# A change to a kernel

A Trainium2 kernel in raw Bass. Each change is traced through the code before it is run; then its result is given, and at the end why.

## The kernel

This version passes the check below. Parts that the changes do not touch are left out, as marked.

~~~python
import numpy as np
import concourse.bass as bass
from concourse import mybir
from contextlib import ExitStack
F32 = mybir.dt.float32
F16 = mybir.dt.float16
ALU = mybir.AluOpType
ACT = mybir.ActivationFunctionType
AX = mybir.AxisListType
# ... lines 10 to 16 stand in the diff
HT = H // 128
QK = 64
EPS = 1e-5
W_SCALE = 64.0
WK_SCALE = 256.0
W3_SCALE = 16.0
CNT_SCALE = 128.0
class Parts:
    pass
def upto(g, per, k):
    return g * per + k
def xcols(g):
    return bass.ds(g * (GP * D), GP * D)
def gcols(g, j):
    return bass.ds(g * (GP * D) + j * D, D)
# ... lines 32 to 38 stand in the diff
        step(pair * 2, 0, lambda k: True)
        step(pair * 2 + 1, 1, lambda k: True)
    for g in range(G - 2, G + lag):
        step(g, g % 2, lambda k, g=g: 0 <= g + k < G)
def is_first(g):
    return isinstance(g, int) and g == 0
def over_layers(eng, programs, unrolled=False):
    before, drain = None, 0
    for step, lead, lag in programs:
        first = 4 if lag else 2
        for g in range(-2, first):
# ... lines 50 to 53 left out
        if not unrolled:
            with eng.Fori(first // 2, G // 2 - 1) as pair:
                step(pair * 2, 0, lambda k: True)
                step(pair * 2 + 1, 1, lambda k: True)
        for g in range(first if unrolled else G - 2, G):
            step(g, g % 2, lambda k, g=g: 0 <= g + k < G)
        before, drain = step, lag
    for g in range(G, G + drain):
        before(g, g % 2, lambda k, g=g: g + k < G)
def reused(g, back=2):
    return not isinstance(g, int) or g >= back
# ... lines 65 to 68 left out
def build(nc, x, adj, W1, b1, gamma, beta, W2, b2, W_qk, W_v, Wv, bv, aw, ab, Wk, bk, w3, a3, out):
    ctx = ExitStack()
    with ctx:
        def sb(name, shape, dt=F32):
            return ctx.enter_context(nc.sbuf_tensor(name, shape, dt))
        def halves(name, shape):
            return [sb(f"{name}_{s}", shape, F16) for s in ("hi", "lo")]
        K = Parts()
        K.bank = [ctx.enter_context(nc.psum_tensor(f"bank{i}", [128, 512], F32)) for i in range(8)]
        K.x = sb("x_resident", [128, GRAPHS * D])
        K.at = sb("adjT_resident", [128, GRAPHS * N])
        K.asum = sb("adj_row_sums", [128, GRAPHS])
        K.ident = sb("ident", [128, 128])
        K.ident16 = sb("ident16", [128, 128], F16)
        K.ones = sb("ones", [128, 128])
        K.ones16 = sb("ones16", [128, 128], F16)
        K.minus_half = sb("minus_half", [128, GP])
        K.w1 = halves("W1T", [128, DT, H])
        K.w2 = halves("W2T", [128, HT, D + 1])
        K.qkv = halves("qkvT", [128, DT, 2 * QK + D])
        K.wk = halves("Wk", [128, DT, 3 * D + 2])
        K.w3 = halves("w3", [128, DT, D + 1])
        K.b1 = sb("b1_col", [128, HT])
        K.w2beta = sb("W2beta_rows", [128, D])
        K.edge_bias = sb("edge_bias", [128, 1])
        K.b2row = sb("b2_parts", [128, D], F16)
        K.bkrow = sb("bk_parts", [128, D], F16)
        K.xd = x.rearrange("g n d -> n g d")
        K.ad = adj.rearrange("g n e -> n g e")
        K.od = out.rearrange("g n d -> n g d")
        K.adjn = [sb(f"adj{p}", [128, GP, N]) for p in range(2)]
        K.adj_in, K.x_in, K.xst_in = ([ctx.enter_context(nc.semaphore(f"{name}{p}")) for p in range(2)]
                                      for name in ("adj_in", "x_in", "xst_in"))
        with ExitStack() as staged:
            K.xst = [staged.enter_context(nc.sbuf_tensor(f"x_staged{p}", [128, GP, D], F32)) for p in range(2)]
            weights = setup(nc, K, staged, W1, b1, gamma, beta, W2, b2, W_qk, W_v, Wv, bv, aw, ab, Wk, bk, w3, a3)
            layer0(nc, K, weights)
        graph_layers(nc, K)
def graph_layers(nc, K):
    with ExitStack() as ctx:
        K.F = front(nc, ctx)
        K.x_new, K.scores_after = {}, {}
# ... lines 111 to 114 left out
        with nc.Block() as block:
            @block.sync
            def _(sp):
                over_layers(sp, [sync(sp) for sync, _, _, _, _ in layers], unrolled=True)
                sp.wait_ge(K.stored, 16 * (G - 1 + GP))
            @block.tensor
            def _(pe):
                over_layers(pe, [tensor(pe) for _, tensor, _, _, _ in layers])
            @block.scalar
            def _(act):
                over_layers(act, [scalar(act) for _, _, scalar, _, _ in layers])
            @block.vector
            def _(dve):
                over_layers(dve, [vector(dve) for _, _, _, vector, _ in layers])
            @block.gpsimd
            def _(pool):
                over_layers(pool, [gpsimd(pool) for _, _, _, _, gpsimd in layers])
def setup(nc, K, ctx, W1, b1, gamma, beta, W2, b2, W_qk, W_v, Wv, bv, aw, ab, Wk, bk, w3, a3):
    def sb(name, shape, dt=F32):
# ... lines 134 to 140 stand in the diff
        assert at + cols <= end
        return tile[:, at:at + cols]
    w1n = staged("x", HT * D).rearrange("p (h d) -> p h d", h=HT)
    w2n = staged("x", DT * H).rearrange("p (d h) -> p d h", d=DT)
    w2g = staged("x", HT * D).rearrange("p (h d) -> p h d", h=HT)
    w2b = staged("x", HT * D).rearrange("p (h d) -> p h d", h=HT)
# ... lines 147 to 160 stand in the diff
    const = sem("const")
    wT_ps, fold_ps = map(sem, ("wT_ps", "fold_ps"))
    folding = sem("folding")
    w2g_ok, w2c_ok, w12_hi, mean_ok, qkv_hi = map(sem, ("w2g_ok", "w2c_ok", "w12_hi", "mean_ok", "qkv_hi"))
    w1_lo, w2_lo = sem("w1_lo"), sem("w2_lo")
    prod_ok, wk3_part, wk3_hi, bk_scaled, row_hi, row_lo = map(
# ... lines 167 to 173 stand in the diff
        (l2v, Wv.rearrange("(t p) o -> p t o", p=128)),
        (w3n, w3.rearrange("(t p) o -> p t o", p=128)),
        (awb, aw.rearrange("a b -> b a").to_broadcast([128, 2 * D])),
        (bvb, bv.rearrange("(a b) -> a b", a=1).to_broadcast([128, D])),
        (abb[:], ab.rearrange("(a b) -> a b", a=1).to_broadcast([128, 1])),
        (a3b, a3.rearrange("(a b) -> a b", a=1).to_broadcast([128, D])),
    ]
    rest_loaded = 16 * len(rest)
    rows = [(b2n[r:r + 1, :], b2.rearrange("(a b) -> a b", a=1)) for r in (0, 32)]
    rows += [(bkn[r:r + 1, :, :], bk.rearrange("(a k) b -> a k b", a=1)) for r in (0, 32)]
    def sync(sp):
# ... lines 185 to 187 left out
        load_x(K, sp, 0, 0)
        load_adj(K, sp, 1, 1)
        load_x(K, sp, 1, 1)
        for dst, src in rest:
            sp.dma_start(dst, src).then_inc(rest_in, 16)
    def constants(pool):
        for m in (K.ident, K.ident16):
            pool.memset(m[:], 0.0).then_inc(const, 1)
        pool.wait_ge(const, 2)
        for m in (K.ident, K.ident16):
            pool.affine_select(out=m[:], in_=m[:], compare_op=ALU.not_equal, fill=1.0, base=0,
                               pattern=[[-1, 128]], channel_multiplier=1).then_inc(const, 1)
        pool.memset(b2n, 0.0).then_inc(const, 1)
        pool.memset(bkn, 0.0).then_inc(const, 1)
        pool.memset(K.ones[:], 1.0).then_inc(const, 1)
        pool.memset(K.ones16[:], 1.0).then_inc(const, 1)
        pool.memset(K.minus_half[:], -0.5).then_inc(const, 1)
        pool.wait_ge(const, 9)
    def sum_rows(pool):
        pool.wait_ge(rows_in, 16 * len(rows))
# ... lines 208 to 218 stand in the diff
        for d in range(DT):
            for h in range(HT):
                m = pe.transpose(K.bank[4 + d][:, h * 128:(h + 1) * 128],
                                 w1n[:, h, d * 128:(d + 1) * 128], K.ident[:])
        m.then_inc(wT_ps, 1)
        for h in range(HT):
            for d in range(DT):
# ... lines 226 to 229 left out
    def fold(pe):
        pe.wait_ge(const, 9)
        pe.wait_ge(w2g_ok, 2)
        for h in range(HT):
            m = pe.matmul(K.bank[6][:, 0:D], K.ones[:], w2g[:, h, :], start=h == 0, stop=h == HT - 1)
        m.then_inc(fold_ps, 1)
        for h in range(HT):
            m = pe.matmul(K.bank[7][:, 0:D], K.ones[:], w2b[:, h, :], start=h == 0, stop=h == HT - 1)
        m.then_inc(fold_ps, 1)
    def turn_qkv(pe):
        pe.wait_ge(rest_in, rest_loaded)
        pe.wait_ge(K.hid_read[0], HT)
        pe.wait_ge(K.hid_read[1], HT)
        for d in range(DT):
            pe.transpose(K.bank[4 + d][:, D:D + 128], wqn[:, d * 128:(d + 1) * 128], K.ident[:])
# ... lines 245 to 248 left out
    def vectors(act):
        with nc.allow_non_contiguous_dma(reason="three short vectors, a value per partition"):
            for dst, src in ((gam, gamma), (bet, beta), (K.b1, b1)):
                act.dma_start(dst[:], src.rearrange("(t p) -> p t", p=128)).then_inc(vec_in, 16)
        act.wait_ge(const, 6)
        for dst, src in rows:
            act.dma_start(dst, src).then_inc(rows_in, 16)
    def high_w1(act):
        act.wait_ge(wT_ps, 1)
        for d in range(DT):
            act.activation(K.w1[0][:, d, :], K.bank[4 + d][:], ACT.Copy, scale=W_SCALE).then_inc(w12_hi, 1)
    def scale_w2(act):
        act.wait_ge(vec_in, 48)
        act.activation(gam_s[:], gam[:], ACT.Copy, scale=W_SCALE).then_inc(folding, 1)
        act.wait_ge(folding, 1)
        act.wait_ge(wT_ps, 2)
        for h in range(HT):
            src = K.bank[6 + h // 2][:, (h % 2) * D:(h % 2 + 1) * D]
            m = act.activation(w2g[:, h, :], src, ACT.Copy, scale=gam_s[:, h:h + 1])
        m.then_inc(w2g_ok, 1)
        for h in range(HT):
            src = K.bank[6 + h // 2][:, (h % 2) * D:(h % 2 + 1) * D]
            m = act.activation(w2b[:, h, :], src, ACT.Copy, scale=bet[:, h:h + 1])
        m.then_inc(w2g_ok, 1)
    def high_w2(act):
        act.wait_ge(w2c_ok, HT + 1)
        act.activation(K.w2[0][:], w2c, ACT.Copy).then_inc(w12_hi, 1)
    def high_qkv(act):
        act.wait_ge(wT_ps, 3)
        for d in range(DT):
            act.activation(K.qkv[0][:, d, :], K.bank[4 + d][:, 0:2 * QK + D], ACT.Copy,
                           scale=W_SCALE).then_inc(qkv_hi, 1)
    def high_rows(act):
        act.wait_ge(const, 11)
        act.activation(bks[:, 2, :], bks[:, 1, :], ACT.Copy, scale=WK_SCALE).then_inc(bk_scaled, 1)
# ... lines 284 to 302 stand in the diff
        for d in range(DT):
            dve.scalar_tensor_tensor(K.w1[1][:, d, :], K.bank[4 + d][:], W_SCALE, K.w1[0][:, d, :],
                                     ALU.mult, ALU.subtract).then_inc(w1_lo, 1)
    def centre_w2(dve):
        dve.wait_ge(fold_ps, 1)
        dve.tensor_scalar(mean, K.bank[6][:, 0:D], 1.0 / H, None, ALU.mult).then_inc(mean_ok, 1)
        dve.wait_ge(mean_ok, 1)
        for h in range(HT):
            dve.tensor_tensor(w2c[:, h, 0:D], w2g[:, h, :], mean, ALU.subtract).then_inc(w2c_ok, 1)
        dve.wait_ge(fold_ps, 2)
        dve.tensor_copy(K.w2beta[:], K.bank[7][:, 0:D]).then_inc(mean_ok, 1)
    def low_w2(dve):
        dve.wait_ge(w12_hi, DT + 1)
        dve.tensor_tensor(K.w2[1][:], w2c, K.w2[0][:], ALU.subtract).then_inc(w2_lo, 1)
    def low_qkv(dve):
        dve.wait_ge(qkv_hi, DT)
        for d in range(DT):
            dve.scalar_tensor_tensor(K.qkv[1][:, d, :], K.bank[4 + d][:, 0:2 * QK + D], W_SCALE,
                                     K.qkv[0][:, d, :], ALU.mult, ALU.subtract).then_inc(W.qkv_lo, 1)
    def low_rows(dve):
        low = slice(32, 33)
# ... lines 324 to 347 stand in the diff
        dve.wait_ge(folding, 5)
        dve.tensor_tensor(K.edge_bias[:], edge[:, 2:3], abb[:], ALU.add).then_inc(W.done, 1)
# ... lines 350 to 367 stand in the diff
    ctx = ExitStack()
    with ctx:
        def sb(name, shape, dt=F32):
            return ctx.enter_context(nc.sbuf_tensor(name, shape, dt))
        def sem(name):
            return ctx.enter_context(nc.semaphore(name))
        def halves(name, shape):
            return [sb(f"{name}_{s}", shape, F16) for s in ("hi", "lo")]
# ... lines 376 to 379 left out
        inc = [sb(f"incT{p}", [128, C], F16) for p in range(2)]
        wcol = halves("wcol", [128, GP])
        cnt, cnt1, rcnt = sb("cnt", [128, GP]), sb("cnt1", [128, GP]), sb("rcnt", [128, GP])
        rcs = halves("rcs", [128, GP])
        incb = [halves(f"incB{p}", [128, C]) for p in range(2)]
        dcl, drc, dpos, dinv = (sb(f"d{i}", [128, GP]) for i in range(4))
        dis = halves("dis", [128, GP])
        dbc = sb("dbc", [128, C])
        pf = [sb(f"P{p}", [128, C]) for p in range(2)]
# ... lines 389 to 395 stand in the diff
        adj_in, x_in, xst, xst_in = K.adj_in, K.x_in, K.xst, K.xst_in
        adjT_ps, adjT_sb, inc_ok, wcol_ok, small, incb_ok = map(
            sem, ("adjT_ps", "adjT_sb", "inc_ok", "wcol_ok", "small", "incb_ok"))
        deg_ps, gram_ps, dinv_ok, dbc_ps, dbc_sb, pf_ok = map(
            sem, ("deg_ps", "gram_ps", "dinv_ok", "dbc_ps", "dbc_sb", "pf_ok"))
        px_ps, px_hi, px_lo = map(sem, ("px_ps", "px_hi", "px_lo"))
        hid_ps, hf_ok, h_hi, h_sq, h_lo, hqs_ok = map(
            sem, ("hid_ps", "hf_ok", "h_hi", "h_sq", "h_lo", "hqs_ok"))
        z_ps, zf_ok, zvar_ok, zrs_ok, zn_ok = map(sem, ("z_ps", "zf_ok", "zvar_ok", "zrs_ok", "zn_ok"))
        y_ps = sem("y_ps")
        dchain = sem("dchain")
        K.hid_read = h_hi, hf_ok
        with nc.Block() as block:
# ... lines 409 to 421 stand in the diff
            @block.tensor
            def _(pe):
                def transpose_adj(g, p):
                    if is_first(g):
                        pe.wait_ge(W.const, 9)
                    pe.wait_ge(adj_in[p], 8 * (g - p) + 16)
                    if reused(g, 1):
                        pe.wait_ge(dbc_sb, upto(g - 1, 1, 1))
                    for j in range(GP):
                        m = pe.transpose(b_adj[:, j * N:(j + 1) * N], adjn[p][:, j, :], K.ident[:])
                    m.then_inc(adjT_ps, 1)
                def hidden(g, p, h):
                    if h == 0 and is_first(g):
                        pe.wait_ge(W.w1_lo, DT)
                    if h == 0 and isinstance(g, int) and g == 1:
                        pe.wait_ge(W.qkv_lo, DT)
# ... lines 438 to 440 left out
                    if h >= 2 or reused(g, 1):
                        pe.wait_ge(h_hi, upto(g, HT, h - 1))
                        pe.wait_ge(hf_ok, upto(g, HT, h - 1))
# ... lines 444 to 447 left out
                def gram(g, p):
# ... lines 449 to 451 left out
                    for j in range(GP):
                        c = slice(j * N, (j + 1) * N)
# ... lines 454 to 456 left out
                def degree(g, p):
# ... lines 458 to 460 left out
                    for j in range(GP):
                        c = slice(j * N, (j + 1) * N)
# ... lines 463 to 472 left out
                def mix_x(g, p, d):
                    if d == 0:
                        pe.wait_ge(xst_in[p], 8 * (g - p) + 16)
# ... lines 476 to 485 left out
                def project(g, j):
                    if j == 0 and is_first(g):
                        pe.wait_ge(W.w2_lo, 1)
                        pe.wait_ge(W.mean_ok, 2)
                    if j >= 2 or reused(g, 1):
                        pe.wait_ge(zf_ok, upto(g, GP, j - 1))
                    for h in range(HT):
                        if j == 0:
                            pe.wait_ge(h_lo, upto(g, HT, h + 1))
                        triple(nc, b_z[j % 2][:, 0:D + 1], [s[:, h, j * N:(j + 1) * N] for s in hs],
                               [w[:, h, :] for w in K.w2], start=h == 0, stop=h == HT - 1)
                def square_sums(g, j):
                    if j == 0:
                        pe.wait_ge(hqs_ok, upto(g, 3, 3))
                    pe.matmul(b_z[j % 2][:, D + 1:D + 2], hqs[:, j * N:(j + 1) * N], K.ones[:, 0:1],
                              start=True, stop=True).then_inc(z_ps, 1)
                def mix_z(g, p, i):
                    if i == 0 and is_first(g):
                        pe.wait_ge(W.row_lo, 2)
# ... lines 505 to 515 left out
                def step(g, p, has):
# ... lines 517 to 550 left out
                    once(g, -1, W.turn_w12, pe)
# ... lines 552 to 556 left out
            def _(act):
                def hidden(g, h):
                    if h == 0 and is_first(g):
                        act.wait_ge(W.vec_in, 48)
                    act.wait_ge(hid_ps, upto(g, HT, h + 1))
                    if reused(g, 1):
                        act.wait_ge(h_lo, upto(g - 1, HT, h + 1))
                        act.wait_ge(h_sq, upto(g - 1, HT, h + 1))
                    act.activation(hf[:, h, :], b_hid[h % 2][:], ACT.Relu, bias=K.b1[:, h:h + 1],
                                   scale=1.0 / W_SCALE).then_inc(hf_ok, 1)
                    if reused(g, 1):
                        act.wait_ge(z_ps, upto(g - 1, GP, GP))
                    act.activation(hs[0][:, h, :], b_hid[h % 2][:], ACT.Relu, bias=K.b1[:, h:h + 1],
                                   scale=1.0 / W_SCALE).then_inc(h_hi, 1)
                def square(g, h):
                    act.wait_ge(hf_ok, upto(g, HT, h + 1))
                    if reused(g, 1):
                        act.wait_ge(hqs_ok, upto(g - 1, 3, 3))
                    act.activation(hq[:, h, :], hf[:, h, :], ACT.Square).then_inc(h_sq, 1)
                def copy_z(g, j):
# ... lines 577 to 579 left out
                    act.activation(zf[:, j, :], b_z[j % 2][:, 0:D + 2], ACT.Copy,
                                   scale=1.0 / W_SCALE).then_inc(zf_ok, 1)
                def copy_degrees(g):
                    act.wait_ge(dbc_ps, upto(g, 1, 1))
                    if reused(g, 1):
                        act.wait_ge(pf_ok, upto(g - 1, 1, 1))
                    act.activation(dbc[:], b_adj[:], ACT.Copy).then_inc(dbc_sb, 1)
                def mixed_high(g, p, d):
                    act.wait_ge(px_ps, upto(g, 2, d + 1))
                    if reused(g):
                        act.wait_ge(hid_ps, upto(g - 2, HT, HT))
# ... lines 591 to 596 stand in the diff
                    once(g, -2, W.vectors, act)
                    if has(-1):
                        copy_z(g - 1, 0)
                    if has(0):
                        mixed_high(g, p, 0)
                    if has(-1):
                        copy_z(g - 1, 1)
# ... lines 604 to 613 stand in the diff
                    if has(0):
                        hidden(g, 0)
                        hidden(g, 1)
                        square(g, 0)
                        hidden(g, 2)
                        square(g, 1)
                        hidden(g, 3)
# ... lines 621 to 623 left out
                    once(g, -1, W.high_w1, act)
                    once(g, -1, W.scale_w2, act)
# ... lines 626 to 637 left out
            def _(dve):
                def incidence(g, p):
# ... lines 640 to 642 left out
                    dve.tensor_scalar(inc[p][:], K.at[:, acols(g)], 0.0, None, ALU.not_equal).then_inc(inc_ok, 1)
                def edge_weights(g):
                    first = K.at[:, acols(g)].rearrange("p (g n) -> p g n", g=GP)[:, :, 0]
                    if reused(g, 1):
                        dve.wait_ge(deg_ps, upto(g - 1, 1, 1))
                    dve.tensor_scalar(wcol[0][:], first, 1.0, None, ALU.mult).then_inc(wcol_ok, 1)
                    dve.wait_ge(wcol_ok, upto(g, 2, 1))
                    dve.tensor_tensor(wcol[1][:], first, wcol[0][:], ALU.subtract).then_inc(wcol_ok, 1)
                def counts(g, p):
                    dve.wait_ge(inc_ok, upto(g, 1, 1))
                    dve.tensor_reduce(cnt[:], inc[p][:].rearrange("p (g n) -> p g n", g=GP), AX.X,
                                      ALU.add).then_inc(small, 1)
                    dve.wait_ge(small, upto(g, 5, 1))
                    dve.tensor_scalar(cnt1[:], cnt[:], 1.0, 1.0 / CNT_SCALE, ALU.max, ALU.mult).then_inc(small, 1)
# ... lines 657 to 661 left out
                    dve.tensor_tensor(rcs[1][:], rcnt[:], rcs[0][:], ALU.subtract).then_inc(small, 1)
                def scale_incidence(g, p, s):
# ... lines 664 to 666 left out
                    dve.tensor_tensor(incb[p][s][:].rearrange("p (g n) -> p g n", g=GP),
                                      inc[p][:].rearrange("p (g n) -> p g n", g=GP),
                                      rcs[s][:, :, None].to_broadcast([128, GP, N]), ALU.mult).then_inc(incb_ok, 1)
                def degrees(g):
                    dve.wait_ge(deg_ps, upto(g, 1, 1))
                    dve.tensor_scalar(dcl[:], b_adj[:, 0:GP], 1e-37, None, ALU.max).then_inc(dchain, 1)
                    dve.tensor_scalar(dpos[:], b_adj[:, 0:GP], 0.0, 1.0 / CNT_SCALE, ALU.is_gt,
                                      ALU.mult).then_inc(dchain, 1)
# ... lines 675 to 677 left out
                    dve.tensor_tensor(dinv[:], drc[:], dpos[:], ALU.mult).then_inc(dchain, 1)
# ... lines 679 to 683 left out
                    dve.tensor_tensor(dis[1][:], dinv[:], dis[0][:], ALU.subtract).then_inc(dinv_ok, 1)
                def hidden_low(g, h):
                    dve.wait_ge(hf_ok, upto(g, HT, h + 1))
                    dve.wait_ge(h_hi, upto(g, HT, h + 1))
                    if reused(g, 1):
                        dve.wait_ge(z_ps, upto(g - 1, GP, GP))
                    dve.tensor_tensor(hs[1][:, h, :], hf[:, h, :], hs[0][:, h, :],
                                      ALU.subtract).then_inc(h_lo, 1)
                def operator(g, p):
# ... lines 693 to 696 left out
                    dve.tensor_tensor(pf[p][:], b_gram[:], dbc[:], ALU.mult).then_inc(pf_ok, 1)
                def mixed_low(g, p, d):
                    dve.wait_ge(px_hi, upto(g, 2, d + 1))
                    if reused(g):
                        dve.wait_ge(hid_ps, upto(g - 2, HT, HT))
                    dve.tensor_tensor(px[p][1][:, d, :], b_mix[d][:], px[p][0][:, d, :],
                                      ALU.subtract).then_inc(px_lo, 1)
                def layer_out(g, p, i):
# ... lines 705 to 708 left out
                    dve.scalar_tensor_tensor(L.pre[p][:, 2 * i:2 * i + 2, :].rearrange("p a b -> p (a b)"),
                                             b_mix[i][:], 0.5, K.x[:, bass.ds(g * (GP * D) + i * 2 * D, 2 * D)],
                                             ALU.mult, ALU.add).then_inc(L.pre_ok, 1)
                def hidden_norm(g):
                    dve.wait_ge(zf_ok, upto(g, GP, GP))
                    dve.tensor_tensor(zm2[:], zf[:, :, D], zf[:, :, D], ALU.mult).then_inc(zvar_ok, 1)
                    dve.wait_ge(zvar_ok, upto(g, 3, 1))
                    dve.scalar_tensor_tensor(zvar[:], zf[:, :, D + 1], W_SCALE / H, zm2[:], ALU.mult,
                                             ALU.subtract).then_inc(zvar_ok, 1)
# ... lines 718 to 720 left out
                    dve.tensor_scalar(zvar[:], zvar[:], 0.0, EPS, ALU.max, ALU.add).then_inc(zvar_ok, 1)
                def normalise(g, p, j):
                    if j == 0 and is_first(g):
                        dve.wait_ge(W.mean_ok, 2)
# ... lines 725 to 728 left out
                    dve.scalar_tensor_tensor(zn[p][:, j, :], zf[:, j, 0:D], zrs[:, j:j + 1], K.w2beta[:],
                                             ALU.mult, ALU.add).then_inc(zn_ok, 1)
                def step(g, p, has):
# ... lines 732 to 745 left out
                        layer_out(g - 1, q, 0)
                        norm_row(L, dve, g - 1, q, 0, 2)
                    if has(1):
                        operator(g + 1, q)
                    once(g, -1, W.low_w1, dve)
                    if has(-1):
                        layer_out(g - 1, q, 1)
# ... lines 753 to 758 stand in the diff
                    if has(-1):
                        norm_variance(L, dve, g - 1, q, 0.25 * EPS)
                    if has(1):
                        mixed_low(g + 1, q, 0)
                        mixed_low(g + 1, q, 1)
                    once(g, -1, W.centre_w2, dve)
                    if has(2):
                        counts(g + 2, p)
                        degrees(g + 2)
# ... lines 768 to 775 stand in the diff
                        scale_incidence(g + 2, p, 0)
                        scale_incidence(g + 2, p, 1)
                over_groups(dve, step, 2, 1)
            @block.gpsimd
            def _(pool):
                def hidden_power(g):
                    pool.wait_ge(zvar_ok, upto(g, 3, 3))
                    if reused(g, 1):
                        pool.wait_ge(zn_ok, upto(g - 1, GP, GP))
                    pool.tensor_tensor(zrs[:], zvar[:], K.minus_half[:], ALU.pow).then_inc(zrs_ok, 1)
                def sum_squares(g, h):
                    pool.wait_ge(h_sq, upto(g, HT, h + 1))
                    if h > 1:
# ... lines 789 to 797 stand in the diff
                    once(g, -2, W.sum_rows, pool)
                    if has(0):
                        norm_scales(K, L, pool, g, p)
                    if has(1):
                        hidden_power(g + 1)
                    if has(2):
# ... lines 804 to 810 stand in the diff
    L.deep = deep
    tiles = tiles or ctx
    def sb(name, shape):
        made = [tiles.enter_context(nc.sbuf_tensor(f"{tag}_{name}{i}", shape, F32)) for i in range(deep)]
        return [made[p % deep] for p in range(2)]
    L.pre, L.st = sb("pre", [128, GP, D]), sb("st", [128, GP, 6])
    L.veps, L.rstd, L.nmr = (sb(name, [128, GP]) for name in ("veps", "rstd", "nmr"))
    L.mdiff, L.m2, L.dd, L.msum, L.mneg = (tiles.enter_context(nc.sbuf_tensor(f"{tag}_{name}", [128, GP], F32))
                                           for name in ("mdiff", "m2", "dd", "msum", "mneg"))
    L.pre_ok, L.st_ok, L.agg, L.mean_ok, L.rstd_ok, L.nmr_ok, L.x_new = (
        ctx.enter_context(nc.semaphore(f"{tag}_{name}"))
        for name in ("pre_ok", "st_ok", "agg", "mean_ok", "rstd_ok", "nmr_ok", "x_new"))
# ... lines 823 to 826 left out
def norm_row(L, dve, g, p, j, per=GP):
    if j % (GP // per) == 0:
        dve.wait_ge(L.pre_ok, upto(g, per, j // (GP // per) + 1))
    if j == 0 and reused(g, L.deep):
        dve.wait_ge(L.mean_ok, upto(g - L.deep, 2, 1))
    dve.bn_stats(L.st[p][:, j, :], L.pre[p][:, j, :]).then_inc(L.st_ok, 1)
def norm_variance(L, dve, g, p, eps):
    dve.wait_ge(L.st_ok, upto(g, GP, GP))
    st = L.st[p]
    dve.tensor_tensor(L.mdiff[:], st[:, :, 1], st[:, :, 4], ALU.subtract).then_inc(L.agg, 1)
    dve.scalar_tensor_tensor(L.m2[:], st[:, :, 2], eps * D, st[:, :, 5], ALU.add, ALU.add).then_inc(L.agg, 1)
    dve.wait_ge(L.agg, upto(g, 4, 1))
    dve.scalar_tensor_tensor(L.dd[:], L.mdiff[:], 0.25, L.mdiff[:], ALU.mult, ALU.mult).then_inc(L.agg, 1)
# ... lines 840 to 842 left out
    dve.scalar_tensor_tensor(L.veps[p][:], L.m2[:], 1.0 / D, L.dd[:], ALU.mult, ALU.add).then_inc(L.agg, 1)
def norm_scales(K, L, pool, g, p):
    pool.wait_ge(L.st_ok, upto(g, GP, GP))
    pool.tensor_tensor(L.msum[:], L.st[p][:, :, 1], L.st[p][:, :, 4], ALU.add).then_inc(L.mean_ok, 1)
    pool.wait_ge(L.mean_ok, upto(g, 2, 1))
    pool.tensor_tensor(L.mneg[:], L.msum[:], K.minus_half[:], ALU.mult).then_inc(L.mean_ok, 1)
# ... lines 849 to 852 left out
    pool.wait_ge(L.mean_ok, upto(g, 2, 2))
    pool.wait_ge(L.rstd_ok, upto(g, 1, 1))
    pool.tensor_tensor(L.nmr[p][:], L.mneg[:], L.rstd[p][:], ALU.mult).then_inc(L.nmr_ok, 1)
def norm_apply(K, L, act, g, p, j):
    if j == 0:
        act.wait_ge(L.nmr_ok, upto(g, 1, 1))
    act.activation(K.x[:, gcols(g, j)], L.pre[p][:, j, :], ACT.Identity,
                   bias=L.nmr[p][:, j:j + 1], scale=L.rstd[p][:, j:j + 1]).then_inc(L.x_new, 1)
# ... lines 861 to 872 left out
    F.base = (layer - 1) * G
# ... lines 874 to 880 left out
def x_high(K, F, L, act, g, p):
# ... lines 882 to 885 left out
    act.activation(F.xs[p][0][:], x_group(K, g), ACT.Copy).then_inc(F.x_hi, 1)
def x_low(K, F, pool, g, p):
# ... lines 888 to 890 left out
    pool.tensor_tensor(F.xs[p][1][:], x_group(K, g), F.xs[p][0][:], ALU.subtract).then_inc(F.x_lo, 1)
def transposed(F, eng, g, p):
    eng.wait_ge(F.xT_in[p], 16 * (F.base + g - p) + 32)
# ... lines 894 to 900 left out
def layer1(nc, K, ctx, tiles):
    def sb(name, shape, dt=F32):
        return tiles.enter_context(nc.sbuf_tensor(f"l1_{name}", shape, dt))
    def sem(name):
        return ctx.enter_context(nc.semaphore(f"l1_{name}"))
# ... lines 906 to 913 left out
    qkv_ps, qkv_sb, k_one, ak_ps = map(sem, ("qkv_ps", "qkv_sb", "k_one", "ak_ps"))
    a_in = [sem(f"a_in{p}") for p in range(2)]
    qa_ok, w_ok, asum_ok, wT_ps, wmax_ok, wneg_ok, wexp_ok, wrec_ok, wn_ok, wB_ps, wgt_ok = map(
        sem, ("qa_ok", "w_ok", "asum_ok", "wT_ps", "wmax_ok", "wneg_ok", "wexp_ok", "wrec_ok", "wn_ok",
# ... lines 918 to 920 left out
    K.qkv_sb, K.asum_ok, K.qa_ok, K.wgt_ok = qkv_sb, asum_ok, qa_ok, wgt_ok
    K.x_new[1], K.scores_after[2] = L.x_new, [(qkv_sb, G * GP)]
    def sync(sp):
        def stage_adj(g, p):
            if reused(g):
                sp.wait_ge(ak_ps, upto(g - 2, 1, 1))
            sp.dma_start(ast[p][:], K.at[:, acols(g)]).then_inc(a_in[p], 16)
# ... lines 928 to 936 left out
    def tensor(pe):
# ... lines 938 to 958 left out
        def score_rows(g):
# ... lines 960 to 962 left out
            pe.transpose(b_sm[0:GP, 0:N], w[:], K.ident[:]).then_inc(wT_ps, 1)
# ... lines 964 to 982 left out
    def scalar(act):
        def copy_qkv(g, p, j):
# ... lines 985 to 988 left out
            act.activation(vqk[p][:, j, 0:D + 2 * QK], b_qkv[j][:, 0:2 * QK + D], ACT.Copy).then_inc(qkv_sb, 1)
# ... lines 990 to 1012 left out
    def vector(dve):
        def weights(g):
# ... lines 1015 to 1017 left out
            dve.tensor_copy(wgt[:], b_sm[:, N:N + GP]).then_inc(wgt_ok, 1)
        def residual(g, p, j):
# ... lines 1020 to 1022 left out
            dve.scalar_tensor_tensor(L.pre[p][:, j, :], vqk[p][:, j, 0:D], wgt[:, j:j + 1],
                                     K.x[:, gcols(g, j)], ALU.mult, ALU.add).then_inc(L.pre_ok, 1)
        def scores(g, p):
# ... lines 1026 to 1029 left out
            dve.tensor_tensor(qa[:], ak[:, :, 0:QK], vqk[p][:, :, D:D + QK], ALU.mult).then_inc(qa_ok, 1)
            dve.tensor_scalar(K.asum[:, bass.ds(g * GP, GP)], ak[:, :, QK], 1.0, None,
                              ALU.mult).then_inc(asum_ok, 1)
# ... lines 1033 to 1035 left out
            dve.tensor_reduce(w[:], qa[:], AX.X, ALU.add).then_inc(w_ok, 1)
        def maximum(g):
            dve.wait_ge(wT_ps, upto(g, 1, 1))
            dve.tensor_reduce(wmax[:], b_sm[0:GP, 0:N], AX.X, ALU.max).then_inc(wmax_ok, 1)
# ... lines 1040 to 1042 left out
            dve.tensor_scalar(wneg[:], wmax[:], -SC, None, ALU.mult).then_inc(wneg_ok, 1)
        def softmax(g):
            dve.wait_ge(wexp_ok, upto(g, 1, 1))
            dve.tensor_scalar(wsc[:], wsum[:], W_SCALE, None, ALU.mult).then_inc(wrec_ok, 1)
# ... lines 1047 to 1051 left out
            dve.tensor_scalar(wn[:], wexp[:], wrec[:], None, ALU.mult).then_inc(wn_ok, 1)
# ... lines 1053 to 1084 left out
def attention_front(nc, K, ctx, layer, width):
    S = Parts()
    S.s_ps, S.s_hi, S.s_lo, S.s_bias, S.sj_ps, S.t_ok, S.e_ok, S.u_ok = (
        ctx.enter_context(nc.semaphore(f"l{layer}_{name}"))
# ... lines 1089 to 1097 left out
def node_scores(nc, K, F, S, pe, g, p, b, weights, column):
    if is_first(g):
        for done, count in K.scores_after[S.layer]:
            pe.wait_ge(done, count)
# ... lines 1102 to 1110 left out
def split_scores(S, dve, g, b):
# ... lines 1112 to 1117 left out
    dve.tensor_tensor(S.s[1][:], sj, S.s[0][:], ALU.subtract).then_inc(S.s_lo, 1)
# ... lines 1119 to 1127 left out
def layer2(nc, K, ctx):
    def sb(name, shape, dt=F32):
        return ctx.enter_context(nc.sbuf_tensor(f"l2_{name}", shape, dt))
    def sem(name):
        return ctx.enter_context(nc.semaphore(f"l2_{name}"))
# ... lines 1133 to 1142 left out
    rsum_ok, reps_ok, rinv_ok, tf_ok, tT_ps, tT_sb = map(
        sem, ("rsum_ok", "reps_ok", "rinv_ok", "tf_ok", "tT_ps", "tT_sb"))
    far_ps, far_ok, near_ps, mid_ps, mid_ok, out_ps, hr_ok = map(
        sem, ("far_ps", "far_ok", "near_ps", "mid_ps", "mid_ok", "out_ps", "hr_ok"))
    lr_ok = sem("lr_ok")
    before = (0, -2, -1, 1)
    F = front_of(K.F, 2)
    K.far_ok, K.hr_ok, K.x_new[2] = far_ok, hr_ok, L.x_new
    K.scores_after[3] = [(S.s_lo, G), (S.s_bias, G), (tT_sb, G)]
# ... lines 1152 to 1229 left out
    def scalar(act):
        def logits(g, j):
# ... lines 1232 to 1236 left out
            act.activation(S.t[:, j * N:(j + 1) * N], b_t[:, j * N:(j + 1) * N], ACT.Identity,
                           bias=S.bias[:, j:j + 1], scale=1.0 / WK_SCALE).then_inc(S.t_ok, 1)
        def copy_far(g, j):
# ... lines 1240 to 1242 left out
            act.activation(far[j][:], b_far[:, 0:D], ACT.Copy).then_inc(far_ok, 1)
        def copy_mid(g, j, n):
# ... lines 1245 to 1247 left out
            act.activation(mid[j][:], b_near[n][:, 0:D], ACT.Copy).then_inc(mid_ok, 1)
        def relu(g, j, n):
# ... lines 1250 to 1252 left out
            act.activation(hr[:, j, :], b_near[n][:, D:2 * D], ACT.Relu,
                           scale=1.0 / WK_SCALE).then_inc(hr_ok, 1)
# ... lines 1255 to 1297 left out
    def vector(dve):
        def residual(g, p, j):
# ... lines 1300 to 1303 left out
            dve.tensor_tensor(L.pre[p][:, j, :], hr[:, j, :], K.x[:, gcols(g, j)],
                              ALU.add).then_inc(L.pre_ok, 1)
        def scores(g):
# ... lines 1307 to 1310 left out
            dve.tensor_scalar(S.bias[:], si, 1.0 / WK_SCALE, K.edge_bias[:], ALU.mult,
                              ALU.add).then_inc(S.s_bias, 1)
        def leaky(g):
# ... lines 1314 to 1316 left out
            dve.scalar_tensor_tensor(S.lr[:], S.t[:], 0.2, S.t[:], ALU.mult, ALU.max).then_inc(lr_ok, 1)
        def transition(g, p):
# ... lines 1319 to 1322 left out
            dve.tensor_tensor(S.u[:], S.e[:], adjn[p][:].rearrange("p g n -> p (g n)"),
                              ALU.mult).then_inc(S.u_ok, 1)
        def row_sums(g):
            dve.wait_ge(S.u_ok, upto(g, 1, 1))
            u = S.u[:].rearrange("p (g n) -> p g n", g=GP)
            dve.tensor_reduce(rsum[:], u, AX.X, ALU.add).then_inc(rsum_ok, 1)
            dve.wait_ge(rsum_ok, upto(g, 1, 1))
            dve.tensor_scalar(reps[:], rsum[:], 1e-12, None, ALU.add).then_inc(reps_ok, 1)
# ... lines 1331 to 1379 left out
def layer3(nc, K, ctx):
    def sb(name, shape, dt=F32):
        return ctx.enter_context(nc.sbuf_tensor(f"l3_{name}", shape, dt))
    def sem(name):
        return ctx.enter_context(nc.semaphore(f"l3_{name}"))
# ... lines 1385 to 1561 left out
def kernel(**inputs):
# ... lines 1563 to 1565 left out
    arrays, args = {}, []
    for name in _INS:
        a = np.ascontiguousarray(inputs[name])
        arrays[f"in_{name}"] = a
        args.append(nc.dram_tensor(f"in_{name}", a.shape, mybir.dt.from_np(a.dtype), kind="ExternalInput").ap())
# ... lines 1571 to 1574 left out
~~~

## The check

Each version is built for the chip and then run in the instruction-level simulator with its race detector on. The run must end, and the outputs must be finite and agree with the reference within bounds. A version can fail by a data race, a semaphore race, a deadlock, NaN or inf, wrong values, a read of memory that it has not written, or a refusal by the build. The simulator fills memory that was never written with NaN and refuses most reads of bytes that still belong to an earlier tile.

## Change 1, to the kernel above

~~~diff
--- before.py
+++ after.py
@@ -10,7 +10,7 @@
 GRAPHS, N, D, H = 64, 128, 256, 512
 GP = 4
 AFTER = 2
-STAGED = 5
+STAGED = 8
 G = GRAPHS // GP
 C = GP * N
 DT = D // 128
@@ -32,7 +32,7 @@
 def acols(g):
     return bass.ds(g * C, C)
 def over_groups(eng, step, lead, lag):
-    first = 4 if lag else 2
+    first = STAGED
     for g in range(-lead, first):
         step(g, g % 2, lambda k, g=g: 0 <= g + k < G)
     with eng.Fori(first // 2, G // 2 - 1) as pair:
@@ -134,7 +134,7 @@
         return ctx.enter_context(nc.sbuf_tensor(name, shape, dt))
     def sem(name):
         return ctx.enter_context(nc.semaphore(name))
-    space = {"x": [K.x, STAGED * GP * D, GRAPHS * D], "at": [K.at, STAGED * C, GRAPHS * N]}
+    space = {"x": [K.x, (STAGED - 2) * GP * D, GRAPHS * D], "at": [K.at, STAGED * C, GRAPHS * N]}
     def staged(where, cols):
         tile, at, end = space[where]
         space[where][1] = at + cols
@@ -147,14 +147,16 @@
     w2c = staged("x", HT * (D + 1)).rearrange("p (h d) -> p h d", h=HT)
     prod = staged("x", 8 * D).rearrange("p (k d) -> p k d", k=8)
     l2k = staged("x", 3 * DT * D).rearrange("p (k t o) -> p k t o", k=3, t=DT)
+    wkf = sb("wkf", [128, DT, 3 * D + 2])
     mean, bvb, a3b = staged("x", D), staged("x", D), staged("x", D)
-    wkf = staged("at", DT * (3 * D + 2)).rearrange("p (t o) -> p t o", t=DT)
     w3f = staged("at", DT * (D + 1)).rearrange("p (t o) -> p t o", t=DT)
     w3n = staged("at", DT * D).rearrange("p (t o) -> p t o", t=DT)
     l2v = staged("at", DT * D).rearrange("p (t o) -> p t o", t=DT)
     wvn = staged("at", DT * D).rearrange("p (t o) -> p t o", t=DT)
-    wqn, b2n, awb = staged("at", D), staged("at", D), staged("at", 2 * D)
-    bkn, bks = (staged("x", 3 * D).rearrange("p (k d) -> p k d", k=3) for _ in range(2))
+    wqn, awb = staged("at", D), staged("at", 2 * D)
+    b2n = staged("at", D)
+    bkn = staged("at", 3 * D).rearrange("p (k d) -> p k d", k=3)
+    bks = bkn
     gam, bet, gam_s = sb("gam", [128, HT]), sb("bet", [128, HT]), sb("gam_scaled", [128, HT])
     abb, ssum, edge = sb("abb", [128, 1]), sb("ssum", [128, DT, 2]), sb("edge", [128, 4])
     w12_in, vec_in, rows_in, rest_in = map(sem, ("w12_in", "vec_in", "rows_in", "rest_in"))
@@ -167,7 +169,7 @@
         sem, ("prod_ok", "wk3_part", "wk3_hi", "bk_scaled", "row_hi", "row_lo"))
     W = Parts()
     W.done, W.w1_lo, W.w2_lo, W.row_lo = sem("weights_done"), w1_lo, w2_lo, row_lo
-    W.mean_ok, W.qkv_lo, W.vec_in, W.const = mean_ok, sem("qkv_lo"), vec_in, const
+    W.mean_ok, W.qkv_lo, W.vec_in, W.const, W.wk_lo = mean_ok, sem("qkv_lo"), vec_in, const, sem("wk_lo")
     rest = [
         (wqn, W_qk), (wvn, W_v.rearrange("(t p) d -> p t d", p=128)),
         (l2k, Wk.rearrange("k (t p) o -> p k t o", p=128)),
@@ -208,11 +210,12 @@
         pool.tensor_tensor(bks[:, 0, :], bkn[:, 0, :], bkn[:, 1, :], ALU.add).then_inc(const, 1)
         pool.wait_ge(const, 10)
         pool.tensor_tensor(bks[:, 1, :], bks[:, 0, :], bkn[:, 2, :], ALU.add).then_inc(const, 1)
-    def low_w3_wk(pool):
+    def low_w3(pool):
         pool.wait_ge(wk3_hi, 1)
-        pool.tensor_tensor(K.w3[1][:], w3f, K.w3[0][:], ALU.subtract)
-        pool.wait_ge(wk3_hi, 2)
-        pool.tensor_tensor(K.wk[1][:], wkf, K.wk[0][:], ALU.subtract).then_inc(W.done, 1)
+        pool.tensor_tensor(K.w3[1][:], w3f, K.w3[0][:], ALU.subtract).then_inc(W.done, 1)
+    def low_wk(pool, d):
+        pool.wait_ge(wk3_hi, d + 2)
+        pool.tensor_tensor(K.wk[1][:, d, :], wkf[:, d, :], K.wk[0][:, d, :], ALU.subtract).then_inc(W.wk_lo, 1)
     def turn_w12(pe):
         pe.wait_ge(const, 4)
         pe.wait_ge(w12_in, 32)
@@ -284,19 +287,17 @@
         act.activation(K.b2row[:], b2n, ACT.Copy).then_inc(row_hi, 1)
         act.wait_ge(bk_scaled, 1)
         act.activation(K.bkrow[:], bks[:, 2, :], ACT.Copy).then_inc(row_hi, 1)
-    def scale_w3_wk(act):
+    def scale_w3(act):
         act.wait_ge(rest_in, rest_loaded)
         act.activation(w3f[:, :, 0:D], w3n, ACT.Copy, scale=W3_SCALE).then_inc(wk3_part, 1)
-        for c, k in ((0, 2), (D + 2, 1), (2 * D + 2, 0)):
-            act.activation(wkf[:, :, c:c + D], l2k[:, k], ACT.Copy, scale=WK_SCALE).then_inc(wk3_part, 1)
-    def high_w3_wk(act):
+    def scale_wk(act, k):
+        c = (2 * D + 2, D + 2, 0)[k]
+        act.activation(wkf[:, :, c:c + D], l2k[:, k], ACT.Copy, scale=WK_SCALE).then_inc(wk3_part, 1)
+    def high_w3(act):
         act.wait_ge(wk3_part, 7)
         act.activation(K.w3[0][:], w3f, ACT.Copy).then_inc(wk3_hi, 1)
-        act.activation(K.wk[0][:], wkf, ACT.Copy).then_inc(wk3_hi, 1)
-        act.wait_ge(wk3_hi, 2)
-        act.wait_ge(row_hi, 2)
-        act.wait_ge(qkv_hi, DT)
-        act.activation(gam_s[:], gam[:], ACT.Copy).then_inc(W.done, 1)
+    def high_wk(act, d):
+        act.activation(K.wk[0][:, d, :], wkf[:, d, :], ACT.Copy).then_inc(wk3_hi, 1)
     def low_w1(dve):
         dve.memset(w2c[:, :, D:D + 1], W_SCALE / H).then_inc(w2c_ok, 1)
         dve.wait_ge(w12_hi, DT)
@@ -324,24 +325,22 @@
         dve.wait_ge(row_hi, 2)
         dve.tensor_tensor(K.b2row[low, :], b2n[low, :], K.b2row[low, :], ALU.subtract).then_inc(row_lo, 1)
         dve.tensor_tensor(K.bkrow[low, :], bks[low, 2, :], K.bkrow[low, :], ALU.subtract).then_inc(row_lo, 1)
-    def products(dve):
+    def products(dve, k):
         dve.wait_ge(rest_in, rest_loaded)
-        for d in range(DT):
-            dve.tensor_tensor(prod[:, 4 + d, :], w3n[:, d, :], a3b, ALU.mult).then_inc(prod_ok, 1)
-        for d in range(DT):
-            for s in range(2):
-                dve.tensor_tensor(prod[:, 2 * d + s, :], l2v[:, d, :], awb[:, s * D:(s + 1) * D],
-                                  ALU.mult).then_inc(prod_ok, 1)
-        for s in range(2):
-            dve.tensor_tensor(prod[:, 6 + s, :], bvb, awb[:, s * D:(s + 1) * D],
-                              ALU.mult).then_inc(prod_ok, 1)
+        for i in range(2):
+            a, b = ((l2v[:, k, :], awb[:, i * D:(i + 1) * D]) if k < 2 else
+                    (w3n[:, i, :], a3b) if k == 2 else (bvb, awb[:, i * D:(i + 1) * D]))
+            dve.tensor_tensor(prod[:, 2 * k + i, :], a, b, ALU.mult).then_inc(prod_ok, 1)
+    def score_sums(dve, k):
+        dve.wait_ge(prod_ok, 8)
+        if k < 2:
+            dve.tensor_reduce(ssum[:, k, :], prod[:, 2 * k:2 * k + 2, :], AX.X, ALU.add).then_inc(folding, 1)
+        elif k == 2:
+            for d in range(DT):
+                dve.tensor_reduce(w3f[:, d, D:D + 1], prod[:, 4 + d, :], AX.X, ALU.add).then_inc(wk3_part, 1)
+        else:
+            dve.tensor_reduce(edge[:, 0:2], prod[:, 6:8, :], AX.X, ALU.add).then_inc(folding, 1)
     def score_columns(dve):
-        dve.wait_ge(prod_ok, 8)
-        for d in range(DT):
-            dve.tensor_reduce(w3f[:, d, D:D + 1], prod[:, 4 + d, :], AX.X, ALU.add).then_inc(wk3_part, 1)
-        for d in range(DT):
-            dve.tensor_reduce(ssum[:, d, :], prod[:, 2 * d:2 * d + 2, :], AX.X, ALU.add).then_inc(folding, 1)
-        dve.tensor_reduce(edge[:, 0:2], prod[:, 6:8, :], AX.X, ALU.add).then_inc(folding, 1)
         dve.wait_ge(folding, 4)
         dve.tensor_scalar(wkf[:, :, D:D + 2], ssum[:], WK_SCALE, None, ALU.mult).then_inc(wk3_part, 1)
         dve.tensor_tensor(edge[:, 2:3], edge[:, 0:1], edge[:, 1:2], ALU.add).then_inc(folding, 1)
@@ -350,18 +349,21 @@
     W.sync = sync
     W.turn_w12, W.fold, W.turn_qkv = turn_w12, fold, turn_qkv
     W.vectors, W.high_w1, W.scale_w2, W.high_w2 = vectors, high_w1, scale_w2, high_w2
-    W.high_qkv, W.high_rows, W.scale_w3_wk, W.high_w3_wk = high_qkv, high_rows, scale_w3_wk, high_w3_wk
+    W.high_qkv, W.high_rows, W.scale_w3, W.scale_wk = high_qkv, high_rows, scale_w3, scale_wk
+    W.high_w3, W.high_wk, W.low_w3, W.low_wk = high_w3, high_wk, low_w3, low_wk
     W.low_w1, W.centre_w2, W.low_w2, W.low_qkv, W.low_rows = low_w1, centre_w2, low_w2, low_qkv, low_rows
-    W.products, W.score_columns = products, score_columns
-    W.constants, W.sum_rows, W.low_w3_wk = constants, sum_rows, low_w3_wk
+    W.products, W.score_sums, W.score_columns = products, score_sums, score_columns
+    W.constants, W.sum_rows = constants, sum_rows
     return W
-def once(g, at, piece, eng):
+def once(g, at, piece, *args):
     if isinstance(g, int) and g == at:
-        piece(eng)
+        piece(*args)
 def load_adj(K, sp, g, p):
     sp.dma_start(K.adjn[p][:], K.ad[:, bass.ds(g * GP, GP), :]).then_inc(K.adj_in[p], 16)
 def load_x(K, sp, g, p):
     sp.dma_start(K.xst[p][:], K.xd[:, bass.ds(g * GP, GP), :]).then_inc(K.xst_in[p], 16)
+    load_resident(K, sp, g, p)
+def load_resident(K, sp, g, p):
     sp.dma_start(K.x[:, xcols(g)].rearrange("p (g d) -> p g d", g=GP),
                  K.xd[:, bass.ds(g * GP, GP), :]).then_inc(K.x_in[p], 16)
 def layer0(nc, K, W):
@@ -389,7 +391,7 @@
         px = [halves(f"px{p}", [128, DT, C]) for p in range(2)]
         hf = sb("hf", [128, HT, C])
         hs = halves("h", [128, HT, C])
-        hq, hqp, hqs = sb("hq", [128, HT, C]), sb("hq_partial", [128, 2, C]), sb("hqs", [128, C])
+        hq, hqs = sb("hq", [128, HT, C]), sb("hqs", [128, C])
         zf, zn = sb("zf", [128, GP, D + 2]), [sb(f"zn{p}", [128, GP, D]) for p in range(2)]
         zm2, zvar, zrs = sb("zm2", [128, GP]), sb("zvar", [128, GP]), sb("zrs", [128, GP])
         L = norm(nc, ctx, "l0", 2)
@@ -409,13 +411,14 @@
             @block.sync
             def _(sp):
                 def load(g, p):
-                    if g == STAGED:
-                        sp.wait_ge(W.done, 3)
-                        sp.wait_ge(W.row_lo, 2)
                     sp.wait_ge(adjT_ps, upto(g - 2, 1, 1))
                     load_adj(K, sp, g, p)
                     sp.wait_ge(px_ps, upto(g - 2, 2, 2))
-                    load_x(K, sp, g, p)
+                    sp.dma_start(K.xst[p][:], K.xd[:, bass.ds(g * GP, GP), :]).then_inc(K.xst_in[p], 16)
+                    if g == STAGED - 2:
+                        sp.wait_ge(W.done, 2)
+                        sp.wait_ge(W.row_lo, 2)
+                    load_resident(K, sp, g, p)
                 W.sync(sp)
                 for g in range(2, G):
                     load(g, g % 2)
@@ -591,6 +594,9 @@
                     act.activation(px[p][0][:, d, :], b_mix[d][:], ACT.Copy).then_inc(px_hi, 1)
                 def copy_adj(g):
                     act.wait_ge(adjT_ps, upto(g, 1, 1))
+                    if isinstance(g, int) and g == STAGED:
+                        act.wait_ge(W.done, 2)
+                        act.wait_ge(W.row_lo, 2)
                     act.activation(K.at[:, acols(g)], b_adj[:], ACT.Copy).then_inc(adjT_sb, 1)
                 def step(g, p, has):
                     q = 1 - p
@@ -604,10 +610,15 @@
                     if has(0):
                         mixed_high(g, p, 1)
                     once(g, 0, W.high_w2, act)
+                    once(g, 0, W.high_rows, act)
                     once(g, 1, W.high_qkv, act)
-                    once(g, 1, W.high_rows, act)
-                    once(g, 2, W.scale_w3_wk, act)
-                    once(g, 3, W.high_w3_wk, act)
+                    once(g, 2, W.scale_w3, act)
+                    once(g, 2, W.scale_wk, act, 0)
+                    once(g, 3, W.scale_wk, act, 1)
+                    once(g, 3, W.scale_wk, act, 2)
+                    once(g, 4, W.high_w3, act)
+                    once(g, 5, W.high_wk, act, 0)
+                    once(g, 6, W.high_wk, act, 1)
                     if has(-1):
                         copy_z(g - 1, 2)
                         copy_z(g - 1, 3)
@@ -753,6 +764,15 @@
                         norm_row(L, dve, g - 1, q, 1, 2)
                         norm_row(L, dve, g - 1, q, 2, 2)
                         norm_row(L, dve, g - 1, q, 3, 2)
+                    once(g, 0, W.products, dve, 0)
+                    once(g, 0, W.products, dve, 1)
+                    once(g, 1, W.products, dve, 2)
+                    once(g, 1, W.products, dve, 3)
+                    once(g, 2, W.score_sums, dve, 0)
+                    once(g, 2, W.score_sums, dve, 1)
+                    once(g, 3, W.score_sums, dve, 2)
+                    once(g, 3, W.score_sums, dve, 3)
+                    once(g, 3, W.score_columns, dve)
                     if has(2):
                         incidence(g + 2, p)
                         edge_weights(g + 2)
@@ -768,8 +788,6 @@
                     once(g, -1, W.low_w2, dve)
                     once(g, 0, W.low_qkv, dve)
                     once(g, 0, W.low_rows, dve)
-                    once(g, 1, W.products, dve)
-                    once(g, 1, W.score_columns, dve)
                     if has(0):
                         hidden_norm(g)
                     if has(2):
@@ -789,9 +807,8 @@
                         pool.wait_ge(hqs_ok, upto(g, 3, h - 1))
                     elif reused(g, 1):
                         pool.wait_ge(z_ps, upto(g - 1, GP, GP))
-                    pool.tensor_tensor((hqs if h == HT - 1 else hqp[:, h - 1, :])[:],
-                                       (hq[:, 0, :] if h == 1 else hqp[:, h - 2, :])[:],
-                                       hq[:, h, :], ALU.add).then_inc(hqs_ok, 1)
+                    pool.tensor_tensor((hqs if h == HT - 1 else hq[:, 0, :])[:], hq[:, 0, :], hq[:, h, :],
+                                       ALU.add).then_inc(hqs_ok, 1)
                 def step(g, p, has):
                     q = 1 - p
                     once(g, -2, W.constants, pool)
@@ -804,7 +821,9 @@
                         sum_squares(g + 2, 1)
                         sum_squares(g + 2, 2)
                         sum_squares(g + 2, 3)
-                    once(g, 1, W.low_w3_wk, pool)
+                    once(g, 2, W.low_w3, pool)
+                    once(g, 3, W.low_wk, pool, 0)
+                    once(g, 4, W.low_wk, pool, 1)
                 over_groups(pool, step, 2, 0)
 def norm(nc, ctx, tag, deep=2, tiles=None):
     L = Parts()
~~~

### Trace

1. Hunks in order.
- `STAGED` 5→8. `over_groups` gets `first = STAGED`. The x staging base becomes `(STAGED - 2) * GP * D`.
- `wkf` becomes its own tile. `b2n` and `bkn` sit in `K.at`, and `bks = bkn`.
- `W.wk_lo` is new.
- `low_w3_wk` is split into `low_w3` and `low_wk(d)`. `scale_w3_wk` and `high_w3_wk` are split, and the `gam_s` increment of `W.done` goes.
- `products(k)` and `score_sums(k)` replace the block at DVE step 1.
- `once` takes extra arguments, and `load_resident` is split out.
- `hqp` is removed. The sync gate moves to g=6 after the `xst` load, and `copy_adj(8)` gets a gate.
- The act, DVE and pool schedules move. `sum_squares` accumulates in `hq[:, 0, :]`.

2. Loop bounds, G=16. The static steps run -lead..7, `Fori(4, 7)` gives pairs 4, 5, 6, that is g=8..13, and the tail starts at 14. No group is missed or doubled, and parity holds because 8 is even. Every `once` position (up to 6 on act, 4 on pool) is below 8, so each piece runs. `copy_adj(g + 2)` with g=6 gives the integer 8, assuming the left-out call matches `incidence(g + 2)`.

3. Staging room. The x base is 6*1024=6144, leaving 10240 columns. Used: w1n, w2n, w2g, w2b 4*1024; w2c 1028; prod 2048; l2k 1536; mean, bvb, a3b 768. The total is 9476, which fits. The at base is 8*512=4096, leaving 4096 columns. Used: w3f 514; w3n, l2v, wvn 1536; wqn 256; awb 512; b2n 256; bkn 768. The total is 3842, and both asserts hold.

4. SBUF total in layer 0, bytes per partition.
- Residents: x 65536, at 32768, asum 256, identities and ones 1536, minus_half 16, w1 4096, w2 4112, qkv 3072, wk 6160, w3 2056, b1 16, w2beta 1024, edge_bias 4, row parts 1024, adjn 4096, xst 8192. Sum 133964.
- Setup: small 84, wkf 6160. Sum 140208.
- Layer 0: inc 2048, small columns 80, incb 4096, d and dis 80, dbc 2048, pf 4096, px 8192, hf 8192, hs 8192, hq 8192, hqs 2048, zf 4128, zn 8192, small 48. Sum 199840.
- Norm: pre 8192, st 192, small 176. Sum 208400.

The Trainium skill's SBUF page gives about 208 KiB usable, 212992 bytes. About 4.6 KB remains, enough for padding of some fifty small tiles. The growth is 6160-4096=2064. Layer 0 lines 376-379 are left out; the printed tiles fit.

5. Does `bks = bkn` destroy a value still needed? Pool writes row 0 from rows 0 and 1, which is elementwise in place. After `pool.wait_ge(const, 10)` it writes row 1 from rows 0 and 2, and old row 1 was already consumed. Act writes row 2 only after `act.wait_ge(const, 11)`, when pool's read of row 2 is complete. DVE reads row 2 after `row_hi` 2. The zero memset precedes the DMA through `const` 6. The values are unchanged.

6. Products. k=0,1 fill slots 0-3 with l2v[k]*awb[i]; k=2 fills 4,5 with w3n*a3b; k=3 fills 6,7 with bvb*awb. These are the old positions. Eight increments precede `dve.wait_ge(prod_ok, 8)`. The `folding` count is gam_s 1, ssum 3, edge 4, then 5. Could DVE's increment satisfy act's `wait_ge(folding, 1)`? DVE reaches step 2 only after `centre_w2`, which waits `fold_ps`, and `fold` waits `w2g_ok` 2, issued after that act wait. That is closed.

7. `wk3_part`: scale_w3 1, scale_wk 3, w3f columns 2, wkf scores 1, in all 7. `high_w3` waits for 7. The column starts (2D+2, D+2, 0) for k=0,1,2 equal the old pairs. `high_wk` has no wait of its own, but act already passed `wk3_part` 7, which covers act's own writes and DVE's columns. `wk3_hi` reaches 1, 2, 3, and `low_wk` waits 2, then 3. Nothing printed in layer 0 reads `K.wk`; the later layers run in another Block, and wkf lives until `layer0` returns.

8. Does the weaker gate (`W.done` 2, `row_lo` 2) cover every staged reader? Done is reached by `low_w3` plus `edge_bias`, both required. `low_w3` follows `high_w3`, hence all l2k and w3n reads by act and the prod reads for w3f. `edge_bias` follows `folding` 5, hence the other prod reads. PE reads of wqn, wvn finish before act passes `wT_ps` 3 at step 1, ahead of `high_w3`. w1n, w2n, w2b and PE's reads of w2g are covered by `wT_ps` and `fold_ps`; DVE's read of w2g in `centre_w2` is covered by its later `edge_bias` increment of `W.done`. w2c is read by `high_w2` and `low_w2`; PE waits `w2_lo`, and act's copies of z follow PE. b2n and bks reads by act precede `row_hi` 2, which DVE awaits before `row_lo`. The removed waits on `row_hi` and `qkv_hi` are thus carried elsewhere.

9. Which writes are gated? Resident x loads for groups 2-5 end at column 6144, below the staging. Load 6 is gated, and 7 and up follow it on sync. K.at groups 0-7 end at 4096, and group 8 is gated on act, which also orders groups 9-15. No overlap is left.

10. Deadlock question: act step 4 waits in `high_w3` for DVE step 3 `score_columns`. DVE's piece sits before `incidence(5)`, `mixed_low(4, ...)` and `hidden_norm(3)`. `hidden_norm(3)` would need copy_z(3,3), which act issues after `high_w3`; the piece stands ahead of it. Before it DVE needs layer_out(2), operator(4) and norm rows of 2. Act has by then passed mixed_high(4,1), whose source depends on operator(4) and on bank b_mix[1] being released by layer_out(2,1), as far as the printed order shows. `mean_ok` for group 0 comes from pool step 0. No cycle is seen.

11. Does the sync gate close a cycle? It waits for pool step 2, which needs h_sq of group 4, act step 4. Held back are x(6), needed by layer_out(6) at DVE step 7, and adj(7). `transpose_adj(7)` waits `dbc_sb` for group 6, behind `degrees(6)`, which DVE issues after `mixed_low(5, ...)`, fed by act step 5. So it comes after the hidden rows of group 4. PE's step body is left out, but this chain does not need it. Pool steps 3 and 4 wait for act steps 5 and 6, matching their own `sum_squares(5)` and `(6)`. No cycle.

12. In-place squares. For h=1, hq0 += hq1 after `h_sq` 2; h=2 waits `hqs_ok` 1; h=3 waits 2 and writes hqs. Act rewrites hq0 for the next group only after `hqs_ok` upto(g-1,3,3). The `z_ps` wait at h=1 still precedes the hqs write. The sum order is unchanged and the operands are all SBUF, legal for GpSimd.

13. `high_rows` at act step 0 waits `const` 11, from pool's step -2, whose `rows_in` comes from act's step -2. DVE products at step 0 wait `rest_in`; those DMAs are issued before any sync gate. Neither blocks.

14. Weighing: no fault is established. The riskiest new access is the resident x(6) load over staged weights, closed by `sp.wait_ge(W.done, 2)` with `row_lo` 2. The residual risks are the left-out step bodies and the SBUF margin. The forecast is a pass.

Verdict before the run: it passes the check (chance of passing: 84 in 100).

### Result

The version passed the check. It also gave the right result on a Trainium2 chip.

## Why change 1 passed

A near version was refused by the build:

~~~text
AssertionError: ran out of SBUF while allocating tensor zn1 (dt.float32[128, 4, 256]); need 4096B, have 2208B (base=227136, top=229344)
  line 1587, in kernel: build(nc, *args, out)
  line 105, in build: layer0(nc, K, weights)
  line 391, in layer0: zf, zn = sb("zf", [128, GP, D + 2]), [sb(f"zn{p}", [128, GP, D]) for p in range(2)]
  line 369, in sb: return ctx.enter_context(nc.sbuf_tensor(name, shape, dt))
~~~

From that version to this one (the hunks that bear on the fault; 3 others are left out):

~~~diff
--- before.py
+++ after.py
@@ -135,5 +135,5 @@
     def sem(name):
         return ctx.enter_context(nc.semaphore(name))
-    space = {"x": [K.x, STAGED * GP * D, GRAPHS * D], "at": [K.at, STAGED * C, GRAPHS * N]}
+    space = {"x": [K.x, (STAGED - 2) * GP * D, GRAPHS * D], "at": [K.at, STAGED * C, GRAPHS * N]}
     def staged(where, cols):
         tile, at, end = space[where]
@@ -147,5 +147,6 @@
     w2c = staged("x", HT * (D + 1)).rearrange("p (h d) -> p h d", h=HT)
     prod = staged("x", 8 * D).rearrange("p (k d) -> p k d", k=8)
-    l2k, wkf = sb("l2k", [128, 3, DT, D]), sb("wkf", [128, DT, 3 * D + 2])
+    l2k = staged("x", 3 * DT * D).rearrange("p (k t o) -> p k t o", k=3, t=DT)
+    wkf = sb("wkf", [128, DT, 3 * D + 2])
     mean, bvb, a3b = staged("x", D), staged("x", D), staged("x", D)
     w3f = staged("at", DT * (D + 1)).rearrange("p (t o) -> p t o", t=DT)
@@ -154,6 +155,7 @@
     wvn = staged("at", DT * D).rearrange("p (t o) -> p t o", t=DT)
     wqn, awb = staged("at", D), staged("at", 2 * D)
-    b2n = sb("b2n", [128, D])
-    bkn, bks = staged("at", 3 * D).rearrange("p (k d) -> p k d", k=3), sb("bk_sums", [128, 3, D])
+    b2n = staged("at", D)
+    bkn = staged("at", 3 * D).rearrange("p (k d) -> p k d", k=3)
+    bks = bkn
     gam, bet, gam_s = sb("gam", [128, HT]), sb("bet", [128, HT]), sb("gam_scaled", [128, HT])
     abb, ssum, edge = sb("abb", [128, 1]), sb("ssum", [128, DT, 2]), sb("edge", [128, 4])
@@ -361,4 +363,6 @@
 def load_x(K, sp, g, p):
     sp.dma_start(K.xst[p][:], K.xd[:, bass.ds(g * GP, GP), :]).then_inc(K.xst_in[p], 16)
+    load_resident(K, sp, g, p)
+def load_resident(K, sp, g, p):
     sp.dma_start(K.x[:, xcols(g)].rearrange("p (g d) -> p g d", g=GP),
                  K.xd[:, bass.ds(g * GP, GP), :]).then_inc(K.x_in[p], 16)
@@ -388,5 +392,5 @@
         hf = sb("hf", [128, HT, C])
         hs = halves("h", [128, HT, C])
-        hq, hqp, hqs = sb("hq", [128, HT, C]), sb("hq_partial", [128, 2, C]), sb("hqs", [128, C])
+        hq, hqs = sb("hq", [128, HT, C]), sb("hqs", [128, C])
         zf, zn = sb("zf", [128, GP, D + 2]), [sb(f"zn{p}", [128, GP, D]) for p in range(2)]
         zm2, zvar, zrs = sb("zm2", [128, GP]), sb("zvar", [128, GP]), sb("zrs", [128, GP])
@@ -411,8 +415,9 @@
                     load_adj(K, sp, g, p)
                     sp.wait_ge(px_ps, upto(g - 2, 2, 2))
-                    if g == STAGED:
+                    sp.dma_start(K.xst[p][:], K.xd[:, bass.ds(g * GP, GP), :]).then_inc(K.xst_in[p], 16)
+                    if g == STAGED - 2:
                         sp.wait_ge(W.done, 2)
                         sp.wait_ge(W.row_lo, 2)
-                    load_x(K, sp, g, p)
+                    load_resident(K, sp, g, p)
                 W.sync(sp)
                 for g in range(2, G):
@@ -760,4 +765,13 @@
                         norm_row(L, dve, g - 1, q, 2, 2)
                         norm_row(L, dve, g - 1, q, 3, 2)
+                    once(g, 0, W.products, dve, 0)
+                    once(g, 0, W.products, dve, 1)
+                    once(g, 1, W.products, dve, 2)
+                    once(g, 1, W.products, dve, 3)
+                    once(g, 2, W.score_sums, dve, 0)
+                    once(g, 2, W.score_sums, dve, 1)
+                    once(g, 3, W.score_sums, dve, 2)
+                    once(g, 3, W.score_sums, dve, 3)
+                    once(g, 3, W.score_columns, dve)
                     if has(2):
                         incidence(g + 2, p)
@@ -765,13 +779,4 @@
                     if has(-1):
                         norm_variance(L, dve, g - 1, q, 0.25 * EPS)
-                    once(g, 1, W.products, dve, 0)
-                    once(g, 1, W.products, dve, 1)
-                    once(g, 2, W.products, dve, 2)
-                    once(g, 2, W.products, dve, 3)
-                    once(g, 3, W.score_sums, dve, 0)
-                    once(g, 3, W.score_sums, dve, 1)
-                    once(g, 4, W.score_sums, dve, 2)
-                    once(g, 4, W.score_sums, dve, 3)
-                    once(g, 4, W.score_columns, dve)
                     if has(1):
                         mixed_low(g + 1, q, 0)
@@ -803,7 +808,6 @@
                     elif reused(g, 1):
                         pool.wait_ge(z_ps, upto(g - 1, GP, GP))
-                    pool.tensor_tensor((hqs if h == HT - 1 else hqp[:, h - 1, :])[:],
-                                       (hq[:, 0, :] if h == 1 else hqp[:, h - 2, :])[:],
-                                       hq[:, h, :], ALU.add).then_inc(hqs_ok, 1)
+                    pool.tensor_tensor((hqs if h == HT - 1 else hq[:, 0, :])[:], hq[:, 0, :], hq[:, h, :],
+                                       ALU.add).then_inc(hqs_ok, 1)
                 def step(g, p, has):
                     q = 1 - p
~~~

The tightest place is SBUF in `layer0`. The builder's message decides it: with `top=229344` and `base=227136`, 2208 B were free for a 4096 B `zn1`.

Printed tiles before `zn1` sum to 195696 B here. The near version adds `l2k` 6144, `bk_sums` 3072, `b2n` 1024 and `hqp` 4096, giving 210032. The remaining 17104 B up to `base` is likely the SBUF page's 16384 B DMA scratch plus 720 B of padding and unprinted tiles.

From `zn1` to the end 12704 B are needed, so the near version was short by 10496. Removing 14336 leaves about 3840 B. `l2k` and `hqp` alone give 10240, still 256 short.

`l2k` fits in `K.x` because staging starts at `(STAGED - 2) * GP * D`: 9476 of 10240 columns, where the old base left 8192. That makes group 6 the first overlapping resident load, held by `if g == STAGED - 2:` and its waits. The in-place `hq[:, 0, :]` sum is protected by act's `hqs_ok` wait for the previous group.

Moving `score_columns` to DVE step 3 also matters. At step 4 it would follow `hidden_norm(3)`, which needs `copy_z(3, 3)`, issued after act's `high_w3`, which waits for `score_columns`: a cycle, not run.

The trace in hindsight. The forecast was right. Step 4 decided it: its printed total of 208400 B recounts correctly. Against the message, the space left is about 3840 B rather than the 4592 B from printed tiles alone, so the doubt about the SBUF margin is settled. Steps 3, 9, 10 and 12 close the staging room, the gated loads, the `high_w3` wait and the in-place sum, and their numbers hold. Step 2 rested on left-out calls, step 8 partly on the unprinted reads of `wvn`, and step 10 on the unprinted PE order. Step 4's allowance for padding was a guess that held.

To carry over. When staging buffers are overlaid on resident tiles to save SBUF, add up every live tile in bytes including the DMA scratch, then check that the first resident write reaching the lowered staging base is the one that waits for the last staged reader. When setup pieces move between pipeline steps, check that the producer stands ahead of any wait on work its consumer's engine issues later.
